# A change to a kernel

A Trainium2 kernel in raw Bass. Each change is traced through the code before it is run; then its result is given, and at the end why.

## The inputs

From the reference program:

~~~python
kernel_name = 'mk_conv_attn_hybrid_d2_conv_nhwc128_r4_824e5c'
~~~

The reference program's inputs, by name, type and shape:

~~~text
x: float32 [16, 16, 16, 32]
L0_conv_w_qkv: float32 [32, 384]
L0_conv_w_out: float32 [128, 32]
L0_conv_b_out: float32 [32]
L0_conv_g_ln: float32 [32]
L0_conv_b_ln: float32 [32]
L1_attn_Wq: float32 [32, 32]
L1_attn_Wk: float32 [32, 32]
L1_attn_Wv: float32 [32, 32]
L1_ffn_W: float32 [32, 32]
L1_ffn_V: float32 [32, 32]
L1_ffn_gamma: float32 [32]
L1_ffn_beta: float32 [32]
~~~

## The kernel

This version passes the check below. Parts that the changes do not touch are left out, as marked.

~~~python
from contextlib import ExitStack
import numpy as np
import concourse.bass as bass
from concourse import mybir
ALU = mybir.AluOpType
ACT = mybir.ActivationFunctionType
F32 = mybir.dt.float32
BF16 = mybir.dt.bfloat16
I32 = mybir.dt.int32
AX_X = mybir.AxisListType.X
P = 128
def conv_attn_rnn(nc, x, w_qkv, w_out, b_out, g_ln, b_ln, w_q, w_k, w_v, w_ffn, v_ffn, gamma, beta, out):
    B, HH, WW, C = x.shape
    T = HH * WW
    G = P // C
    R = B // G
    HALVES = T // P
    HEADS = w_out.shape[0] // C
    TW = HALVES * P
    TB = G * HALVES
    ATTN_SCALE = float(C) ** -0.5
    MASKED = -1e30
    EPS = 1e-5
    assert (P, G, R, HALVES, HEADS) == (128, 4, 4, 2, 4)
    STRIDE = 4
    CHUNKS = T // STRIDE
    WARM = 12
    LEAD = -(-WARM // STRIDE)
    STEPS = WARM + STRIDE
    CHAINS = 2
    RPC = R // CHAINS
    AGREE = 2.0 ** -20
    EARLY = (6, 2, 2, 1)
    KA = (2, 1, 2, 1)
    MID = (3, 3)
    TAIL = (15, 3, 0, 8, 11)
    with ExitStack() as ctx:
        def sb(name, shape, dt=F32):
            return ctx.enter_context(nc.sbuf_tensor(name, shape, dt))
        def sem(name):
            return ctx.enter_context(nc.semaphore(name))
        bank = [ctx.enter_context(nc.psum_tensor(f"bank{i}", [P, 512], F32)) for i in range(8)]
# ... lines 43 to 57 left out
        gam4 = small4[:, 5 * C:5 * C + 1]
        bet4 = small4[:, 5 * C + 1:5 * C + 2]
        small_bd = sb("small_bd", [P, 5, G, C])
        wvT_bd = sb("wvT_bd", [P, P])
# ... lines 62 to 82 left out
        gn_rs = sb("gn_rs", [P, R])
        xnT = sb("xnT", [P, R, TW])
        xnT_b = sb("xnT_b", [P, R, TW], BF16)
        xn1 = sb("xn1", [P, R, HALVES, G, C + 1])
        xb = sb("xb", [P, R, G * HALVES, C])
        qmax_b = sb("qmax_b", [P, R, HALVES, G, HEADS], BF16)
        kmax_b = sb("kmax_b", [P, R, G], BF16)
        qshift = sb("qshift", [P, R, P], BF16)
        kshift = sb("kshift", [P, R, P], BF16)
        eqk = sb("eqk", [P, R, G, 512])
        gram = sb("gram", [C + 1, R, G * P])
        ksum_r = sb("ksum_r", [P, R, G])
        ctxo = sb("ctxo", [P, R, G, P + HEADS])
        qsum_r = sb("qsum_r", [P, R, G, HALVES * HEADS])
        z4 = sb("z4", [P, R, G * HALVES, HEADS * C])
        z = sb("z", [P, R, G * HALVES, C])
        zg = sb("zg", [P, R, G * HALVES, C])
        sq = sb("sq", [P, 2, R, G * HALVES, C])
        ln_sum = sb("ln_sum", [P, 3, R, G * HALVES])
        ln_mean = sb("ln_mean", [P, 3, R, G * HALVES])
        ln_ve = sb("ln_ve", [P, 3, R, G * HALVES])
        ln_rs = sb("ln_rs", [P, 3, R, G * HALVES])
        ln_sd = sb("ln_sd", [P, R, G * HALVES])
        t1 = sb("t1", [P, R, G * HALVES, C])
        tc = sb("tc", [P, 2, R, G * HALVES, C])
        tn = sb("tn", [P, 2, R, HALVES, G, C])
        tnT = sb("tnT", [P, R, TW])
        tnT_b = sb("tnT_b", [P, R, TW], BF16)
        uT = sb("uT", [P, R, TW])
        uT_b = sb("uT_b", [P, R, TW], BF16)
        v1 = sb("v1", [P, R, HALVES, G, 2 * C])
        smax_b = sb("smax_b", [P, R, HALVES, G], BF16)
        sshift = sb("sshift", [P, R, P], BF16)
        probsT = eqk[:, :, :, 0:3 * P]
        pvT = z4[:].rearrange("p r k c -> p r (k c)")[:, :, 0:2 * TW].rearrange("p r (b t) -> p r b t", b=2)
        psum_r = sb("psum_r", [P, R, G * HALVES])
        attn = sb("attn", [P, R, G * HALVES, C])
        t2 = sb("t2", [P, R, G * HALVES, C])
        tn2T = sb("tn2T", [P, R, TW])
        wxT = sb("wxT", [P, R, TW])
        bn_stats = sb("bn_stats", [P, R, 6])
        bn_mv = sb("bn_mv", [P, 2])
        bn_tot = sb("bn_tot", [P, 2])
        bn_sc = sb("bn_sc", [P, 8])
        wxn = sb("wxn", [P, STRIDE, R, CHUNKS])
        ys = sb("ys", [P, R, CHUNKS, STRIDE])
        warm = sb("warm", [P, WARM, R, CHUNKS])
        out_tok = sb("out_tok", [P, R, G, HALVES, C])
        diff = sb("diff", [P, R, CHUNKS - 1])
        worst = sb("worst", [P, 2])
        again = sb("again", [1, 1], I32)
        state = sb("state", [P, R, STRIDE])
        s_x = [sem(f"s_x{r}") for r in range(R)]
        s_wraw = sem("s_wraw")
        s_wsmall = sem("s_wsmall")
        s_rep = sem("s_rep")
        s_wqk4 = sem("s_wqk4")
        s_small4 = sem("s_small4")
        s_wout = sem("s_wout")
        s_lnp = sem("s_lnp")
        s_ident = sem("s_ident")
        s_idle = sem("s_idle")
        s_rows = sem("s_rows")
        s_const = sem("s_const")
        s_pool = sem("s_pool")
        s_dve = sem("s_dve")
        s_xT = sem("s_xT")
        s_gnve = sem("s_gnve")
        s_gnrs = sem("s_gnrs")
        s_xnT = sem("s_xnT")
        s_xnTb = sem("s_xnTb")
        s_xnk = sem("s_xnk")
        s_xn1 = sem("s_xn1")
        s_xb = sem("s_xb")
        s_wqkb = sem("s_wqkb")
        s_wprep = sem("s_wprep")
        s_wpe = sem("s_wpe")
        s_wev = sem("s_wev")
        s_maxA = sem("s_maxA")
        s_redA = sem("s_redA")
        s_negA = sem("s_negA")
        s_shA = sem("s_shA")
        s_qk = sem("s_qk")
        s_expA = sem("s_expA")
        s_gram = sem("s_gram")
        s_gramS = sem("s_gramS")
        s_ctx = sem("s_ctx")
        s_ctxS = sem("s_ctxS")
        s_out = sem("s_out")
        s_z4 = sem("s_z4")
        s_z = sem("s_z")
        s_t1 = sem("s_t1")
        s_sqin = [sem(f"s_sqin{n}") for n in range(3)]
        s_sq = [sem(f"s_sq{n}") for n in range(3)]
        s_ve = [sem(f"s_ve{n}") for n in range(3)]
        s_rs = [sem(f"s_rs{n}") for n in range(3)]
        s_sd = sem("s_sd")
        s_tn = [sem(f"s_tn{n}") for n in range(2)]
        s_T = sem("s_T")
        s_tnT = sem("s_tnT")
        s_tnTb = sem("s_tnTb")
        s_u = sem("s_u")
        s_uT = sem("s_uT")
        s_uTb = sem("s_uTb")
        s_v1 = sem("s_v1")
        s_maxB = sem("s_maxB")
        s_redB = sem("s_redB")
        s_negB = sem("s_negB")
        s_shB = sem("s_shB")
        s_st = sem("s_st")
        s_expB = sem("s_expB")
        s_pv = sem("s_pv")
        s_pvT = sem("s_pvT")
        s_pvk = sem("s_pvk")
        s_attn = sem("s_attn")
        s_T2 = sem("s_T2")
        s_tn2T = sem("s_tn2T")
        s_wx = sem("s_wx")
        s_wxS = sem("s_wxS")
        s_bnin = sem("s_bnin")
        s_bnp = sem("s_bnp")
        s_bnve = sem("s_bnve")
        s_bnrs = sem("s_bnrs")
        s_wxn = sem("s_wxn")
        s_zero = sem("s_zero")
        s_pre = [sem(f"s_pre{c}") for c in range(CHAINS)]
        s_y = [sem(f"s_y{c}") for c in range(CHAINS)]
        s_yT = sem("s_yT")
        s_fin = sem("s_fin")
        s_stored = sem("s_stored")
        s_worst = sem("s_worst")
        s_votes = sem("s_votes")
        s_flag = sem("s_flag")
        s_mm = sem("s_mm")
        s_state = sem("s_state")
        s_kept = sem("s_kept")
        def place(s):
            at = (s - WARM) // STRIDE
            return (s - WARM) % STRIDE, at, max(0, -at)
        def step_by_step(engine):
            engine.wait_ge(s_flag, 1)
            return engine.If(engine.value_load(again[0:1, 0:1], min_val=0, max_val=P) > 0)
        xbank = [bank[4], bank[5], bank[6], bank[5]]
        assert R == 4
        tbank = [bank[4], bank[5], bank[5], bank[5]]
        vbank = [bank[7], bank[7], bank[7], bank[5]]
        wbank = [bank[4], bank[4], bank[4], bank[7]]
        def neg_banks(r):
            return (bank[7], bank[7]) if r == 0 else (bank[5], bank[5])
        block = ctx.enter_context(nc.Block())
        @block.sync
        def _(sp):
            def load(r):
                for h in range(HALVES):
                    sp.dma_start(x_tok[:, h, r],
                                 x.rearrange("b (h q) w c -> h (q w) b c", h=HALVES)[h, :, G * r:G * (r + 1)])\
                        .then_inc(s_x[r], 16)
            load(0)
            sp.dma_start(w_raw[:, 0:3 * P], w_qkv).then_inc(s_wraw, 16)
            load(1)
            load(2)
            sp.dma_start(wout_sb[:], w_out).then_inc(s_wout, 16)
            sp.dma_start(brow[C:C + 1, :], b_out.rearrange("(a c) -> a c", a=1)).then_inc(s_wout, 16)
# ... lines 246 to 253 left out
            def store(time):
                for r in range(R):
                    sp.wait_ge(s_fin, time * R + r + 1)
                    sp.dma_start(out.rearrange("b (h q) w c -> (q w) (b h) c", h=HALVES)[:, TB * r:TB * (r + 1)],
                                 out_tok[:, r].rearrange("p g h c -> p (g h) c")).then_inc(s_stored, 16)
# ... lines 259 to 264 left out
        def _(pool):
            count = [0]
            def link(ins):
                count[0] += 1
                ins.then_inc(s_pool, 1)
                pool.wait_ge(s_pool, count[0])
            def select(t, op, fill, base, pattern, mult=1):
                return pool.affine_select(out=t, in_=t, compare_op=op, fill=fill, base=base,
                                          pattern=pattern, channel_multiplier=mult)
            link(pool.memset(ident[:], 0.0))
            select(ident[:], ALU.not_equal, 1.0, 0, [[-1, P]]).then_inc(s_ident, 1)
# ... lines 276 to 279 left out
            def gn(r):
                pool.wait_ge(s_gnve, r + 1)
                pool.tensor_tensor(gn_rs[:, r:r + 1], gn_ve[:, r:r + 1], halfneg[:, 0:1], ALU.pow).then_inc(s_gnrs, 1)
            def gn_cast(r):
                pool.wait_ge(s_xnT, r + 1)
                pool.tensor_copy(xnT_b[:, r], xnT[:, r]).then_inc(s_xnTb, 1)
# ... lines 286 to 299 left out
            for r in range(R):
                pool.wait_ge(s_x[r], 16 * HALVES)
                pool.tensor_tensor(xb[:, r].rearrange("p (h g) c -> p h g c", h=HALVES), x_tok[:, :, r],
                                   bln_bc[:, None, None, :].broadcast_to([P, HALVES, G, C]), ALU.add).then_inc(s_xb, 1)
            link(pool.memset(sel8[:], 0.0))
            link(select(sel8[:], ALU.not_equal, 1.0, 0, [[-1, 8], [0, P]]))
# ... lines 306 to 313 left out
            def heads(r):
                pool.wait_ge(s_z4, G * (r + 1))
                link(pool.tensor_tensor(z4[:, r, :, 0:2 * C], z4[:, r, :, 0:2 * C], z4[:, r, :, 2 * C:4 * C], ALU.add))
                pool.tensor_tensor(z[:, r], z4[:, r, :, 0:C], z4[:, r, :, C:2 * C], ALU.add).then_inc(s_z, 1)
                pool.wait_ge(s_z, r + 1)
                link(pool.tensor_tensor(zg[:, r], z[:, r], gln_bc[:, None, :].broadcast_to([P, 8, C]), ALU.mult))
            def power(n, r):
                pool.wait_ge(s_ve[n], r + 1)
                pool.tensor_tensor(ln_rs[:, n, r], ln_ve[:, n, r], halfneg[:], ALU.pow).then_inc(s_rs[n], 1)
                if n == 0:
                    pool.wait_ge(s_rs[0], r + 1)
                    link(pool.tensor_tensor(zg[:, r], zg[:, r],
                                            ln_rs[:, 0, r][:, :, None].broadcast_to([P, G * HALVES, C]), ALU.mult))
                    pool.tensor_tensor(t1[:, r], zg[:, r], xb[:, r], ALU.add).then_inc(s_t1, 1)
            heads(0)
            pool.wait_ge(s_xb, R)
# ... lines 330 to 340 left out
            for r in range(2):
                power(2, r)
            pool.wait_ge(s_bnve, 1)
            pool.tensor_tensor(bn_sc[:, 1:2], bn_sc[:, 0:1], halfneg[:, 0:1], ALU.pow).then_inc(s_bnrs, 1)
            pool.memset(state[:, :, 0:STRIDE - 1], 0.0).then_inc(s_kept, 1)
            with step_by_step(pool):
                with pool.Fori(0, CHUNKS) as j:
                    pool.wait_ge(s_state, (j + 1) * STRIDE + 1)
                    pool.tensor_copy(ys[:, :, bass.ds(j, 1), :], state[:, :, None, :]).then_inc(s_kept, 1)
        @block.scalar
        def _(act):
            def evac(dst, src, ready, n, done):
                act.wait_ge(ready, n)
                act.copy(dst, src).then_inc(done, 1)
            evac(wqk4[:], bank[0][:, 0:2 * P], s_rep, 1, s_wqk4)
            def xn1_out(r):
                evac(xn1[:, r, :, :, 0:C], xbank[r][:, 0:256].rearrange("p (h g c) -> p h g c", h=2, g=G),
                     s_xnk, r + 1, s_xn1)
            def exp_a(r):
                for g in range(G):
                    act.wait_ge(s_qk, r * G + g + 1)
                    act.activation(eqk[:, r, g], bank[g][:], ACT.Exp).then_inc(s_expA, 1)
            def square(n, src, r):
                act.wait_ge(s_sqin[n], r + 1)
                act.activation(sq[:, n % 2, r], src[:, r], ACT.Square).then_inc(s_sq[n], 1)
            def square_z(r):
                act.wait_ge(s_z, r + 1)
                act.activation(sq[:, 0, r], z[:, r], ACT.Square).then_inc(s_sq[0], 1)
            def gram_out(r):
                evac(gram[:, r], bank[4][0:C + 1, :], s_gram, r + 1, s_gramS)
            def turned(r):
                evac(tnT[:, r], tbank[r][:, 0:TW], s_T, r + 1, s_tnT)
                evac(tnT_b[:, r], tbank[r][:, 0:TW], s_T, r + 1, s_tnTb)
            def projected(r):
                evac(uT_b[:, r], bank[6][:, 0:TW], s_u, r + 1, s_uTb)
                evac(uT[:, r], bank[6][:, 0:TW], s_u, r + 1, s_uT)
                evac(v1[:, r, :, :, 0:C], bank[6][:, 256:512].rearrange("p (h g c) -> p h g c", h=2, g=G),
                     s_u, r + 1, s_v1)
            def values_out(r):
                evac(pvT[:, r], vbank[r][:].rearrange("p (b t) -> p b t", b=2), s_pv, 2 * (r + 1), s_pvT)
            def exp_b(r):
                for g in range(G):
                    act.wait_ge(s_st, r * G + g + 1)
                    act.activation(probsT[:, r, g], bank[g][:, 0:3 * P], ACT.Exp).then_inc(s_expB, 1)
            def turned_2(r):
                evac(tn2T[:, r], wbank[r][:, 0:TW], s_T2, r + 1, s_tn2T)
            def ffn_out(r):
                evac(wxT[:, r], wbank[r][:, 0:TW], s_wx, r + 1, s_wxS)
            def deviation(r):
                act.wait_ge(s_ve[2], r + 1)
                act.activation(ln_sd[:, r], ln_ve[:, 2, r], ACT.Sqrt).then_inc(s_sd, 1)
            def square_1(r):
                square(1, tc[:, 0], r)
            def square_2(r):
                square(2, tc[:, 1], r)
            for r in range(3):
                xn1_out(r)
            exp_a(0)
            xn1_out(3)
            evac(small4[:], bank[7][:, 0:5 * C + 2], s_rep, 2, s_small4)
            gram_out(0)
            for r in range(1, R):
                exp_a(r)
                if r == R - 1:
                    turned(0)
                if r >= 2:
                    square_z(r - 2)
                if r == R - 1:
                    projected(0)
                gram_out(r)
                if r >= 2:
                    square_1(r - 2)
            square_z(2)
            exp_b(0)
            turned(1)
            projected(1)
            square_1(2)
            square_z(3)
            turned(2)
            exp_b(1)
            projected(2)
            square_1(3)
            values_out(0)
            turned(3)
            square_2(0)
            exp_b(2)
            projected(3)
            values_out(1)
            turned_2(0)
            ffn_out(0)
            square_2(1)
            exp_b(3)
            values_out(2)
            act.activation(table_in[:], ones_f[:], ACT.Sqrt)
            values_out(3)
            turned_2(1)
            ffn_out(1)
            square_2(2)
            deviation(2)
            square_2(3)
            turned_2(2)
            deviation(3)
            ffn_out(2)
            turned_2(3)
            ffn_out(3)
            act.activation(table_in[:], halfneg[:, 0:1], ACT.Sigmoid)
            for s in range(STEPS):
                m, at, j0 = place(s)
                for c in range(CHAINS):
                    rr = slice(c * RPC, (c + 1) * RPC)
                    dst = warm[:, s, rr, j0:] if s < WARM else ys[:, rr, :, s - WARM]
                    if s == 0:
                        if c == 0:
                            act.wait_ge(s_rows, 2)
                        act.wait_ge(s_wxn, 1)
                        src = wxn[:, m, rr, 0:CHUNKS - j0]
                    else:
                        act.wait_ge(s_pre[c], s)
                        src = bank[2 * c + s % 2][:, 0:RPC * CHUNKS].rearrange("p (r j) -> p r j", r=RPC)[:, :, j0:]
                    act.activation(dst, src, ACT.Sigmoid).then_inc(s_y[c], 1)
            with step_by_step(act):
                with act.Fori(0, CHUNKS) as j:
                    act.wait_ge(s_kept, j + 1)
                    for m in range(STRIDE):
                        act.wait_ge(s_mm, j * STRIDE + (m + 1))
                        act.activation(state[:, :, m], bank[m % 4][:, 0:R], ACT.Sigmoid).then_inc(s_state, 1)
        @block.vector
        def _(dve):
            count = [0]
            def link(ins):
                count[0] += 1
                ins.then_inc(s_dve, 1)
                dve.wait_ge(s_dve, count[0])
            dve.memset(idle_b[:], 1.0).then_inc(s_idle, 1)
            dve.memset(qshift[:], 0.0)
            dve.memset(kshift[:], 0.0)
            dve.memset(sshift[:], 0.0)
            dve.memset(ones_f[:], 1.0)
            dve.memset(xn1[:, :, :, :, C:], 1.0)
            dve.memset(proj[:], 0.0).then_inc(s_rows, 1)
            dve.wait_ge(s_rows, 1)
            dve.wait_ge(s_ident, 1)
            dve.tensor_copy(ident_b[:], ident[:])
            link(dve.tensor_scalar(negid_b[:], ident[:], -1.0, None, ALU.mult))
            def gn_stats_of(r):
                dve.wait_ge(s_xT, r + 1)
                link(dve.bn_stats(gn_stats[:, r], xbank[r][:, 0:TW]))
                link(dve.bn_aggr(gn_mv[:, r], gn_stats[:, r]))
                dve.tensor_scalar(gn_ve[:, r:r + 1], gn_mv[:, r, 1:2], EPS, None, ALU.add).then_inc(s_gnve, 1)
            def gn_apply(r):
                dve.wait_ge(s_gnrs, r + 1)
                dve.tensor_scalar(xnT[:, r], xbank[r][:, 0:TW], gn_mv[:, r, 0:1], gn_rs[:, r:r + 1],
                                  ALU.subtract, ALU.mult).then_inc(s_xnT, 1)
            def weights_1():
                dve.wait_ge(s_const, 2)
                dve.wait_ge(s_wout, 32)
                for b in range(G):
                    dve.tensor_copy(ctxo[:, b, :, P:P + HEADS],
                                    blockmask[:, :, 0:1].rearrange("p h o -> p o h").broadcast_to([P, G, HEADS]))
                link(dve.tensor_reduce(wout_sum[:], wout_sb[:], AX_X, ALU.add))
                link(dve.tensor_scalar(wout_sum[:], wout_sum[:], 1.0 / C, None, ALU.mult))
                link(dve.tensor_scalar(wout_c[:], wout_sb[:], wout_sum[:, 0:1], ATTN_SCALE, ALU.subtract, ALU.mult))
                dve.tensor_tensor(wout_bd[:], wout_c[:, None, :].broadcast_to([P, HEADS, C]), blockmask[:],
                                  ALU.mult).then_inc(s_wprep, 1)
                link(dve.tensor_reduce(bsum[C:C + 1, :], brow[C:C + 1, :], AX_X, ALU.add))
                link(dve.tensor_scalar(bsum[C:C + 1, :], bsum[C:C + 1, :], 1.0 / C, None, ALU.mult))
                dve.tensor_scalar(proj[C:C + 1, 0:C], brow[C:C + 1, :], bsum[C:C + 1, 0:1], None, ALU.subtract)
                dve.memset(proj[C:C + 1, P:P + 1], 1.0)
            def weights_2():
                dve.wait_ge(s_wpe, 1)
                dve.tensor_copy(wv_t[:], bank[7][:, 0:C]).then_inc(s_wev, 1)
            def weights_3():
                dve.wait_ge(s_wpe, 2)
                dve.tensor_copy(proj[0:C, 0:P], bank[7][0:C, 0:P]).then_inc(s_wev, 1)
            def weights_4():
                dve.wait_ge(s_small4, 1)
                dve.tensor_tensor(small_bd[:], small4[:, 0:5 * C].rearrange("p (n c) -> p n c", n=5)[:, :, None, :]
                                  .broadcast_to([P, 5, G, C]), blockmask[:, None].broadcast_to([P, 5, G, C]),
                                  ALU.mult).then_inc(s_wprep, 1)
            def weights_5():
                dve.wait_ge(s_wpe, 3)
                dve.tensor_scalar(score_bd[:], bank[7][:, 0:P], ATTN_SCALE, None, ALU.mult)
                dve.tensor_copy(wvT_bd[:], bank[7][:, P:2 * P])
                dve.tensor_copy(wT_bd[:], bank[7][:, 2 * P:3 * P])
                dve.tensor_copy(vT_bd[:], bank[7][:, 3 * P:4 * P]).then_inc(s_wev, 1)
                dve.memset(v1[:, :, :, :, C + 1:], 0.0)
                dve.memset(v1[:, :, :, :, C:C + 1], 1.0)
                dve.memset(warm[:, :, :, 0:LEAD], 0.0).then_inc(s_rows, 1)
            def max_a(r):
                for g in range(G):
                    dve.wait_ge(s_maxA, r * G + g + 1)
                    dve.tensor_reduce(qmax_b[:, r, :, g, :],
                                      bank[g][:, 0:256].rearrange("p (h e d) -> p h e d", h=2, d=C), AX_X, ALU.max)
                    dve.tensor_reduce(kmax_b[:, r, g:g + 1], bank[g][:, 256:512], AX_X, ALU.max).then_inc(s_redA, 1)
            def shift_a(r):
                dve.wait_ge(s_negA, r + 1)
                dve.tensor_copy(qshift[0:32, r], neg_banks(r)[0][0:32, 384:])
                dve.tensor_copy(kshift[0:G, r], neg_banks(r)[1][0:G, 256:384]).then_inc(s_shA, 1)
            def contexts(r):
                m = [bank[5 + half][:, 0:272].rearrange("p (g n) -> p g n", g=2) for half in range(2)]
                for half in range(2):
                    dve.wait_ge(s_ctx, 2 * r + half + 1)
                    ins = dve.reciprocal(ksum_r[:, r, 2 * half:2 * half + 2], m[half][:, :, P])
                link(ins)
                for g in range(G):
                    ins = dve.scalar_tensor_tensor(
                        out=ctxo[:, r, g, 0:P], in0=m[g // 2][:, g % 2, 0:P], scalar=ksum_r[:, r, g:g + 1],
                        in1=blockmask[:].rearrange("p h c -> p (h c)"), op0=ALU.mult, op1=ALU.mult)
                    if g % 2:
                        ins.then_inc(s_ctxS, 1)
            def heads(r, gs):
                for g in gs:
                    dve.wait_ge(s_out, r * G + g + 1)
                    o = bank[(7, 4)[g % 2]][:, 0:264].rearrange("p (h n) -> p h n", h=2)
                    rq = qsum_r[:, r, g].rearrange("p (h e) -> p h e", h=2)
                    link(dve.reciprocal(rq, o[:, :, P:P + HEADS]))
                    dve.tensor_tensor(z4[:, r].rearrange("p (h g) (e c) -> p g h e c", h=2, e=HEADS)[:, g],
                                      o[:, :, 0:P].rearrange("p h (e c) -> p h e c", e=HEADS),
                                      rq[:, :, :, None].broadcast_to([P, 2, HEADS, C]), ALU.mult).then_inc(s_z4, 1)
            def bc(t):
                return t[:, :, None].broadcast_to([P, G * HALVES, C])
            def variance(n, r):
                dve.wait_ge(s_sq[n], r + 1)
                link(dve.tensor_reduce(ln_sum[:, n, r], sq[:, n % 2, r], AX_X, ALU.add))
                dve.tensor_scalar(ln_ve[:, n, r], ln_sum[:, n, r], 1.0 / C, EPS, ALU.mult, ALU.add).then_inc(s_ve[n], 1)
            def center(n, src, r):
                link(dve.tensor_reduce(ln_mean[:, n, r], src[:, r], AX_X, ALU.add))
                link(dve.tensor_scalar(ln_mean[:, n, r], ln_mean[:, n, r], 1.0 / C, None, ALU.mult))
                dve.tensor_tensor(tc[:, n - 1, r], src[:, r], bc(ln_mean[:, n, r]), ALU.subtract).then_inc(s_sqin[n], 1)
            def normalize(n, r):
                if n == 2 and r >= 2:
                    dve.wait_ge(s_sd, r - 1)
                    link(dve.reciprocal(ln_rs[:, n, r], ln_sd[:, r]))
                else:
                    dve.wait_ge(s_rs[n], r + 1)
                dve.tensor_tensor(tn[:, n - 1, r].rearrange("p h g c -> p (h g) c"), tc[:, n - 1, r],
                                  bc(ln_rs[:, n, r]), ALU.mult).then_inc(s_tn[n - 1], 1)
            def gain(r):
                dve.wait_ge(s_t1, r + 1)
                center(1, t1, r)
            def max_b(r):
                for g in range(G):
                    dve.wait_ge(s_maxB, r * G + g + 1)
                    dve.tensor_reduce(smax_b[:, r, 0, g:g + 1], bank[g][:, 0:P], AX_X, ALU.max)
                    dve.tensor_reduce(smax_b[:, r, 1, g:g + 1], bank[g][:, P:3 * P], AX_X, ALU.max).then_inc(s_redB, 1)
            def shift_b(r):
                dve.wait_ge(s_negB, r + 1)
                dve.tensor_copy(sshift[0:8, r], bank[5][0:8, 0:P]).then_inc(s_shB, 1)
            def attend(r):
                dve.wait_ge(s_pvk, r + 1)
                pv = vbank[r][:].rearrange("p (k n) -> p k n", n=2 * C)
                link(dve.reciprocal(psum_r[:, r], pv[:, :, C]))
                dve.tensor_tensor(attn[:, r], pv[:, :, 0:C], bc(psum_r[:, r]), ALU.mult).then_inc(s_attn, 1)
            def add_attention(r):
                dve.wait_ge(s_attn, r + 1)
                link(dve.tensor_tensor(t2[:, r], attn[:, r], t1[:, r], ALU.add))
                center(2, t2, r)
            def wx_stats(r):
                dve.wait_ge(s_wxS, r + 1)
                link(dve.bn_stats(bn_stats[:, r], wxT[:, r]))
            gn_stats_of(0)
            dve.wait_ge(s_wqk4, 1)
            dve.tensor_copy(wqk4_b[:], wqk4[:]).then_inc(s_wqkb, 1)
            gn_apply(0)
            dve.wait_ge(s_xnT, 1)
            dve.tensor_copy(xnT_b[:, 0], xnT[:, 0]).then_inc(s_xnTb, 1)
            gn_stats_of(1)
            gn_apply(1)
            gn_stats_of(2)
            max_a(0)
            weights_2()
            gn_apply(2)
            shift_a(0)
            gn_stats_of(3)
            weights_1()
            gn_apply(3)
            weights_3()
            for r in range(R):
                if r == 3:
                    normalize(1, 0)
                if r >= 1:
                    contexts(r - 1)
                if r == 2:
                    variance(0, 0)
                if r + 1 < R:
                    max_a(r + 1)
                if r == 0:
                    weights_4()
                if r >= 1:
                    heads(r - 1, (0,))
                if r + 1 < R:
                    shift_a(r + 1)
                if r == 0:
                    weights_5()
                if r == 2:
                    gain(0)
                if r >= 1:
                    heads(r - 1, (1,))
                if r == 2:
                    variance(1, 0)
                if r == 3:
                    variance(0, 1)
# ... lines 643 to 645 left out
                    heads(r - 1, (3,))
            max_b(0)
            gain(1)
            shift_b(0)
            variance(1, 1)
            variance(0, 2)
            contexts(3)
            normalize(1, 1)
            heads(3, range(G))
            gain(2)
            max_b(1)
            variance(1, 2)
            shift_b(1)
            normalize(1, 2)
            variance(0, 3)
            gain(3)
            variance(1, 3)
            max_b(2)
            normalize(1, 3)
            attend(0)
            shift_b(2)
            add_attention(0)
            variance(2, 0)
            normalize(2, 0)
            max_b(3)
            attend(1)
            shift_b(3)
            add_attention(1)
            wx_stats(0)
            variance(2, 1)
            normalize(2, 1)
            attend(2)
            add_attention(2)
            attend(3)
            variance(2, 2)
            add_attention(3)
            normalize(2, 2)
            variance(2, 3)
            wx_stats(1)
            normalize(2, 3)
            wx_stats(2)
            wx_stats(3)
            link(dve.bn_aggr(bn_mv[:], bn_stats[:].rearrange("p r n -> p (r n)")))
            dve.scalar_tensor_tensor(out=bn_mv[:, 1:2], in0=bn_mv[:, 0:1], scalar=bn_mv[:, 0:1], in1=bn_mv[:, 1:2],
                                     op0=ALU.mult, op1=ALU.add).then_inc(s_bnin, 1)
            dve.wait_ge(s_bnp, 1)
            dve.tensor_scalar(bn_sc[:, 2:3], bank[6][:, 0:1], -1.0, None, ALU.mult)
            link(dve.tensor_copy(bn_tot[:], bank[6][:, 0:2]))
            link(dve.scalar_tensor_tensor(out=bn_sc[:, 3:4], in0=bn_tot[:, 0:1], scalar=bn_sc[:, 2:3],
                                          in1=bn_tot[:, 1:2], op0=ALU.mult, op1=ALU.add))
            dve.tensor_scalar(bn_sc[:, 0:1], bn_sc[:, 3:4], EPS, None, ALU.add).then_inc(s_bnve, 1)
            dve.wait_ge(s_bnrs, 1)
            link(dve.tensor_tensor(bn_sc[:, 4:5], bn_sc[:, 1:2], gam4, ALU.mult))
            link(dve.scalar_tensor_tensor(out=bn_sc[:, 6:7], in0=bn_sc[:, 4:5], scalar=bn_sc[:, 2:3], in1=bet4,
                                          op0=ALU.mult, op1=ALU.add))
            for s in range(STRIDE):
                m = place(s)[0]
                dve.tensor_scalar(wxn[:, m], wxT[:].rearrange("p r (j m) -> p m r j", m=STRIDE)[:, m],
                                  bn_sc[:, 4:5], bn_sc[:, 6:7], ALU.mult, ALU.add).then_inc(s_wxn, 1)
            def residual(time):
                for r in range(R):
                    dve.wait_ge(s_yT, time * R + r + 1)
                    dve.tensor_tensor(
                        out_tok[:, r].rearrange("p g h c -> p h g c"),
                        bank[4 + r][:, 0:TW].rearrange("p (h g c) -> p h g c", h=HALVES, g=G),
                        t2[:, r].rearrange("p (h g) c -> p h g c", h=HALVES), ALU.add).then_inc(s_fin, 1)
            dve.memset(state[:, :, STRIDE - 1:], 0.0).then_inc(s_state, 1)
            residual(0)
            link(dve.tensor_tensor(diff[:], warm[:, WARM - 1, :, 1:], ys[:, :, 0:CHUNKS - 1, STRIDE - 1], ALU.subtract))
            link(dve.tensor_tensor(diff[:], diff[:], diff[:], ALU.mult))
            link(dve.tensor_reduce(worst[:, 0:1], diff[:].rearrange("p r j -> p (r j)"), AX_X, ALU.max))
            dve.tensor_scalar(worst[:, 1:2], worst[:, 0:1], AGREE ** 2, None, ALU.is_gt).then_inc(s_worst, 1)
            dve.wait_ge(s_votes, 1)
            dve.tensor_copy(again[:], bank[0][0:1, 0:1]).then_inc(s_flag, 1)
            with step_by_step(dve):
                dve.wait_ge(s_stored, 16 * R)
                residual(1)
        @block.tensor
        def _(pe):
            def rows(t, g):
                return t[C * g:C * (g + 1)]
            def keep_awake(n, blocks=4, at=7):
                for _ in range(n):
                    pe.matmul(bank[at][:, 0:blocks * P], idle_b[:, 0:P], idle_b[:, 0:blocks * P],
                              start=True, stop=True)
            rep = rep_id[:].rearrange("p g c -> p (g c)")
            def x_in(r):
                pe.wait_ge(s_x[r], 16 * HALVES)
                if r == 3:
                    pe.wait_ge(s_xn1, 2)
                for h in range(HALVES):
                    ins = pe.transpose(xbank[r][:, h * P:(h + 1) * P], x_tok[:, h, r].rearrange("p g c -> p (g c)"),
                                       ident[:])
                ins.then_inc(s_xT, 1)
            def x_back(r):
                pe.wait_ge(s_xnT, r + 1)
                for h in range(HALVES):
                    ins = pe.transpose(xbank[r][:, h * P:(h + 1) * P], xnT[:, r, h * P:(h + 1) * P], ident[:])
                ins.then_inc(s_xnk, 1)
            def value_weights():
                pe.transpose(bank[7][:, 0:C], w_raw[:, 2 * P:3 * P], ident[0:C, 0:C]).then_inc(s_wpe, 1)
            def projection():
                pe.wait_ge(s_wev, 1)
                pe.wait_ge(s_wprep, 1)
                pe.matmul(bank[7][0:C, 0:P], wv_t[:], wout_bd[:].rearrange("p h c -> p (h c)"),
                          start=True, stop=True).then_inc(s_wpe, 1)
            def small_rows():
                pe.wait_ge(s_wsmall, 16 * 7)
                pe.wait_ge(s_wev, 2)
                pe.matmul(bank[7][:, 0:5 * C + 2], rep, w_raw[:, 3 * P:], start=True, stop=True).then_inc(s_rep, 1)
            def small_blocks():
                pe.wait_ge(s_wprep, 2)
                bd = [small_bd[:, n].rearrange("p g c -> p (g c)") for n in range(5)]
                pe.matmul(bank[7][:, 0:P], bd[0], bd[1], start=True, stop=True)
                for n in range(3):
                    ins = pe.transpose(bank[7][:, (n + 1) * P:(n + 2) * P], bd[2 + n], ident[:])
                ins.then_inc(s_wpe, 1)
# ... lines 763 to 775 left out
            def neg_a(r):
                if r == 0:
                    pe.wait_ge(s_wev, 1)
                if r == 1:
                    pe.wait_ge(s_xn1, R)
                pe.wait_ge(s_redA, G * (r + 1))
                pe.matmul(neg_banks(r)[0][0:32, 384:], qmax_b[:, r].rearrange("p h g e -> p (h g e)"), negid_b[:],
                          start=True, stop=True)
                pe.matmul(neg_banks(r)[1][0:G, 256:384], kmax_b[:, r], negid_b[:], start=True, stop=True).then_inc(s_negA, 1)
            def queries(r):
                for g in range(G):
                    if r == 0 and g % 2 == 0:
                        pe.wait_ge(s_xn1, 1)
                        keep_awake(KA[0], at=4)
                    if r == 1 and g % 2 == 0:
                        pe.wait_ge(s_xn1, 3)
                        keep_awake(KA[1], at=6)
                    pe.wait_ge(s_redA, r * G + g + 1)
                    pe.matmul(bank[g][:, 0:256], rows(wqk4, g)[:, 0:P], rows(xnT, g)[:, r, :],
                              start=True, stop=True)
            def keys(r, h):
                if r + h <= 1:
                    keep_awake(KA[2 + r], at=(4, 6)[r])
                for g in range(G):
                    pe.matmul(bank[g][:, 256 + h * P:256 + (h + 1) * P], rows(xnT, g)[:, r, h * P:(h + 1) * P],
                              rows(wqk4, g)[:, P:2 * P], start=False, stop=True, skip_group_check=True)
            def shifts_a(r):
                pe.wait_ge(s_shA, r + 1)
                if r == 0:
                    pe.wait_ge(s_const, 1)
                for g in range(G):
                    for h in range(HALVES):
                        pe.matmul(bank[g][:, h * P:(h + 1) * P], sel32[:, h * G + g, :], qshift[:, r],
                                  start=False, stop=True, skip_group_check=True)
                    for h in range(HALVES):
                        ins = pe.matmul(bank[g][:, 256 + h * P:256 + (h + 1) * P], sel4[:, g, :], kshift[:, r],
                                        start=False, stop=True, skip_group_check=True)
                    ins.then_inc(s_qk, 1)
# ... lines 814 to 826 left out
            def contexts(r):
                pe.wait_ge(s_gramS, r + 1)
                if r == 0:
                    pe.wait_ge(s_wev, 2)
                for g in range(G):
                    ins = pe.matmul(bank[5 + g // 2][:, 136 * (g % 2):136 * (g % 2) + P + 1],
                                    gram[:, r, g * P:(g + 1) * P], proj[:], start=True, stop=True)
                    if g % 2:
                        ins.then_inc(s_ctx, 1)
# ... lines 836 to 861 left out
            def project(r):
                if r:
                    pe.wait_ge(s_v1, r)
                else:
                    pe.wait_ge(s_ctxS, 6)
                pe.wait_ge(s_tnT, r + 1)
                pe.matmul(bank[6][:, 0:TW], score_bd[:], tnT[:, r], start=True, stop=True)
                for h in range(HALVES):
                    ins = pe.matmul(bank[6][:, 256 + h * P:256 + (h + 1) * P], tnT[:, r, h * P:(h + 1) * P],
                                    wvT_bd[:], start=True, stop=True)
                ins.then_inc(s_u, 1)
            def max_b(r):
# ... lines 874 to 877 left out
                if r:
                    pe.wait_ge(s_expB, r * G)
                else:
                    pe.wait_ge(s_expA, R * G)
                for h in range(HALVES):
# ... lines 883 to 891 left out
            def neg_b(r):
                pe.wait_ge(s_redB, G * (r + 1))
                if r:
                    pe.wait_ge(s_tnTb, r + 1)
                pe.matmul(bank[5][0:8, 0:P], smax_b[:, r].rearrange("p h g -> p (h g)"), negid_b[:],
                          start=True, stop=True).then_inc(s_negB, 1)
            def scores(r, ks):
                if ks == 0:
                    pe.wait_ge(s_uT, r + 1)
                for g in range(G):
                    pe.wait_ge(s_redB, r * G + g + 1)
                    pe.matmul(bank[g][:, 256 * ks:256 * ks + TW - ks * P], rows(tnT, g)[:, r, ks * P:(ks + 1) * P],
                              rows(uT, g)[:, r, ks * P:TW], start=(ks == 0), stop=True,
                              skip_group_check=(ks == 1))
            def masks(r):
                for g in range(G):
                    for ks in range(HALVES):
                        pe.matmul(bank[g][:, 256 * ks:256 * ks + P], ident_b[:], mask_st[:],
                                  start=False, stop=True, skip_group_check=True)
            def shifts_b(r):
                pe.wait_ge(s_shB, r + 1)
                for g in range(G):
                    for ks in range(HALVES):
                        for qs in range(ks, HALVES):
                            at = 256 * ks + (qs - ks) * P
                            ins = pe.matmul(bank[g][:, at:at + P], sel8[:, qs * G + g, :], sshift[:, r],
                                            start=False, stop=True, skip_group_check=True)
                    ins.then_inc(s_st, 1)
            def values(r, b):
                if r == 0:
                    pe.wait_ge(s_z4, G * R)
                elif r < 3:
                    pe.wait_ge(s_attn, r)
                else:
                    pe.wait_ge(s_shB, R)
                pe.wait_ge(s_v1, r + 1)
                for g in (2 * b, 2 * b + 1):
                    pe.wait_ge(s_expB, r * G + g + 1)
                    for ks in range(HALVES):
                        ins = pe.matmul(vbank[r][64 * (g % 2):64 * (g % 2) + 64, b * TW + ks * P:(b + 1) * TW],
                                        v1[:, r, ks, g, :], probsT[:, r, g, 256 * ks:TW + ks * P],
                                        start=(ks == 0), stop=(ks == 1))
                ins.then_inc(s_pv, 1)
            def values_back(r):
                pe.wait_ge(s_pvT, r + 1)
                for h in range(HALVES):
                    for b in range(2):
                        ins = pe.transpose(vbank[r][:, (2 * h + b) * P:(2 * h + b + 1) * P],
                                           pvT[:, r, b, h * P:(h + 1) * P], ident[:])
                ins.then_inc(s_pvk, 1)
            def turn_2(r):
                pe.wait_ge(s_tn[1], r + 1)
                if r == 3:
                    pe.wait_ge(s_attn, 3)
                elif r:
                    pe.wait_ge(s_wxS, r)
                for h in range(HALVES):
                    ins = pe.transpose(wbank[r][:, h * P:(h + 1) * P], tn[:, 1, r, h].rearrange("p g c -> p (g c)"),
                                       ident[:])
                ins.then_inc(s_T2, 1)
            def ffn(r):
                pe.wait_ge(s_tn2T, r + 1)
                pe.matmul(wbank[r][:, 0:TW], wT_bd[:], tn2T[:, r], start=True, stop=True).then_inc(s_wx, 1)
            pe.wait_ge(s_idle, 1)
            keep_awake(EARLY[0])
# ... lines 957 to 978 left out
            for r in range(R):
                if r >= 1:
                    contexts(r - 1)
                if r + 1 < R:
# ... lines 983 to 986 left out
                    grams(r)
                    outs(r - 1, (0,) if r else ())
                    queries(r + 1)
                    neg_a(r + 1)
                    outs(r - 1, (1,) if r else ())
                    keys(r + 1, 0)
                    outs(r - 1, (2,) if r else ())
                    if r == 0:
                        small_blocks()
                    keys(r + 1, 1)
                    outs(r - 1, (3,) if r else ())
                    shifts_a(r + 1)
                else:
                    turn(0)
                    outs(r - 1, (0,))
# ... lines 1002 to 1016 left out
            for r in range(R):
                if r == 0:
                    turn(1)
                    outs(3, (2, 3))
                else:
                    values(r - 1, 0)
                if r == 0:
# ... lines 1024 to 1028 left out
                    pe.wait_ge(s_expB, G)
                    keep_awake(MID[1], at=3)
                if r >= 1:
                    values(r - 1, 1)
                if r + 1 < R:
                    max_b(r + 1)
                if r == 2:
                    turn_2(0)
                if r == 3:
                    values(3, 0)
                if r >= 1:
                    values_back(r - 1)
                if r == 2:
                    ffn(0)
                if r + 1 < R:
                    scores(r + 1, 0)
                    neg_b(r + 1)
                    scores(r + 1, 1)
                    if r + 2 < R:
                        turn(r + 2)
                    masks(r + 1)
                    shifts_b(r + 1)
            values(3, 1)
            turn_2(1)
            values_back(3)
            ffn(1)
            keep_awake(TAIL[0], at=3)
            for r in range(2, R):
                turn_2(r)
                keep_awake(TAIL[1], at=3)
                ffn(r)
                keep_awake(TAIL[2 + r - 2], at=3)
            pe.wait_ge(s_bnin, 1)
            pe.matmul(bank[6][:, 0:2], groupavg[:].rearrange("p g c -> p (g c)"), bn_mv[:],
                      start=True, stop=True).then_inc(s_bnp, 1)
            keep_awake(TAIL[4], at=3)
            def part(c, s):
                return bank[2 * c + s % 2][:, 0:RPC * CHUNKS].rearrange("p (r j) -> p r j", r=RPC)
            def inputs(c, s):
                m, at, j0 = place(s)
                if s >= 3:
                    pe.wait_ge(s_y[c], s - 1)
                if s < STRIDE:
                    pe.wait_ge(s_wxn, s + 1)
                pe.matmul(part(c, s)[:, :, j0:], ident[:], wxn[:, m, c * RPC:(c + 1) * RPC, j0 + at:CHUNKS + at],
                          start=True, stop=False)
            for c in range(CHAINS):
                inputs(c, 1)
            for s in range(1, STEPS):
                j0 = place(s)[2]
                for c in range(CHAINS):
                    rr = slice(c * RPC, (c + 1) * RPC)
                    src = warm[:, s - 1, rr, j0:] if s <= WARM else ys[:, rr, :, s - 1 - WARM]
                    pe.wait_ge(s_y[c], s)
                    pe.matmul(part(c, s)[:, :, j0:], vT_bd[:], src, start=False, stop=True).then_inc(s_pre[c], 1)
                    if s + 1 < STEPS:
                        inputs(c, s + 1)
            def back(time):
                for r in range(R):
                    if time:
                        pe.wait_ge(s_fin, R)
                    else:
                        pe.wait_ge(s_y[r // RPC], STEPS)
                    for h in range(HALVES):
                        js = slice(h * CHUNKS // 2, (h + 1) * CHUNKS // 2)
                        ins = pe.transpose(bank[4 + r][:, h * P:(h + 1) * P],
                                           ys[:, r, js].rearrange("p j m -> p (j m)"), ident[:])
                    ins.then_inc(s_yT, 1)
            back(0)
            pe.wait_ge(s_worst, 1)
            pe.matmul(bank[0][0:1, 0:1], worst[:, 1:2], ones_f[:], start=True, stop=True).then_inc(s_votes, 1)
            with step_by_step(pe):
                with pe.Fori(0, CHUNKS) as j:
                    for m in range(STRIDE):
                        pe.matmul(bank[m % 4][:, 0:R], ident[:], wxn[:, m, :, bass.ds(j, 1)], start=True, stop=False)
                        pe.wait_ge(s_state, j * STRIDE + (m + 1))
                        pe.matmul(bank[m % 4][:, 0:R], vT_bd[:], state[:, :, (m + STRIDE - 1) % STRIDE],
                                  start=False, stop=True).then_inc(s_mm, 1)
                pe.wait_ge(s_kept, CHUNKS + 1)
                back(1)
_INS = ["x", "L0_conv_w_qkv", "L0_conv_w_out", "L0_conv_b_out", "L0_conv_g_ln", "L0_conv_b_ln", "L1_attn_Wq",
        "L1_attn_Wk", "L1_attn_Wv", "L1_ffn_W", "L1_ffn_V", "L1_ffn_gamma", "L1_ffn_beta"]
def kernel(**inputs):
    import concourse.bacc as _bacc
    from concourse.bass_utils import run_bass_kernel_spmd as _run
    nc = _bacc.Bacc("TRN2", target_bir_lowering=False, num_devices=1)
    arrays, args = {}, []
    for name in _INS:
        a = np.ascontiguousarray(inputs[name])
        arrays[f"in_{name}_dram"] = a
        args.append(nc.dram_tensor(f"in_{name}_dram", a.shape, mybir.dt.from_np(a.dtype), kind="ExternalInput").ap())
    shape = np.asarray(inputs["x"]).shape
    args.append(nc.dram_tensor("out_0_dram", shape, F32, kind="ExternalOutput").ap())
# ... lines 1122 to 1125 left out
~~~

## The check

Each version is built for the chip and then run in the instruction-level simulator with its race detector on. The run must end, and the outputs must be finite and agree with the reference within bounds. A version can fail by a data race, a semaphore race, a deadlock, NaN or inf, wrong values, a read of memory that it has not written, or a refusal by the build. The simulator fills memory that was never written with NaN and refuses most reads of bytes that still belong to an earlier tile.

## Change 1, to the kernel above

~~~diff
--- before.py
+++ after.py
@@ -122,7 +122,6 @@
         wxT = sb("wxT", [P, R, TW])
         bn_stats = sb("bn_stats", [P, R, 6])
         bn_mv = sb("bn_mv", [P, 2])
-        bn_tot = sb("bn_tot", [P, 2])
         bn_sc = sb("bn_sc", [P, 8])
         wxn = sb("wxn", [P, STRIDE, R, CHUNKS])
         ys = sb("ys", [P, R, CHUNKS, STRIDE])
@@ -199,7 +198,9 @@
         s_tn2T = sem("s_tn2T")
         s_wx = sem("s_wx")
         s_wxS = sem("s_wxS")
+        s_bnst = sem("s_bnst")
         s_bnin = sem("s_bnin")
+        s_bnsc = sem("s_bnsc")
         s_bnp = sem("s_bnp")
         s_bnve = sem("s_bnve")
         s_bnrs = sem("s_bnrs")
@@ -385,6 +386,8 @@
             def turned_2(r):
                 evac(tn2T[:, r], wbank[r][:, 0:TW], s_T2, r + 1, s_tn2T)
             def ffn_out(r):
+                if r == R - 1:
+                    act.wait_ge(s_bnst, R)
                 evac(wxT[:, r], wbank[r][:, 0:TW], s_wx, r + 1, s_wxS)
             def deviation(r):
                 act.wait_ge(s_ve[2], r + 1)
@@ -438,8 +441,8 @@
             square_2(2)
             deviation(2)
             square_2(3)
+            deviation(3)
             turned_2(2)
-            deviation(3)
             ffn_out(2)
             turned_2(3)
             ffn_out(3)
@@ -452,8 +455,10 @@
                     if s == 0:
                         if c == 0:
                             act.wait_ge(s_rows, 2)
-                        act.wait_ge(s_wxn, 1)
-                        src = wxn[:, m, rr, 0:CHUNKS - j0]
+                        act.wait_ge(s_bnsc, 1)
+                        act.activation(dst, wxT[:, rr].rearrange("p r (j m) -> p m r j", m=STRIDE)[:, m, :, 0:CHUNKS - j0],
+                                       ACT.Sigmoid, bias=bn_sc[:, 6:7], scale=bn_sc[:, 4:5]).then_inc(s_y[c], 1)
+                        continue
                     else:
                         act.wait_ge(s_pre[c], s)
                         src = bank[2 * c + s % 2][:, 0:RPC * CHUNKS].rearrange("p (r j) -> p r j", r=RPC)[:, :, j0:]
@@ -596,8 +601,8 @@
                 link(dve.tensor_tensor(t2[:, r], attn[:, r], t1[:, r], ALU.add))
                 center(2, t2, r)
             def wx_stats(r):
-                dve.wait_ge(s_wxS, r + 1)
-                link(dve.bn_stats(bn_stats[:, r], wxT[:, r]))
+                dve.wait_ge(s_wx if r == R - 1 else s_wxS, r + 1)
+                dve.bn_stats(bn_stats[:, r], wbank[r][:, 0:TW] if r == R - 1 else wxT[:, r]).then_inc(s_bnst, 1)
             gn_stats_of(0)
             dve.wait_ge(s_wqk4, 1)
             dve.tensor_copy(wqk4_b[:], wqk4[:]).then_inc(s_wqkb, 1)
@@ -685,20 +690,21 @@
             normalize(2, 3)
             wx_stats(2)
             wx_stats(3)
+            dve.wait_ge(s_bnst, R)
             link(dve.bn_aggr(bn_mv[:], bn_stats[:].rearrange("p r n -> p (r n)")))
             dve.scalar_tensor_tensor(out=bn_mv[:, 1:2], in0=bn_mv[:, 0:1], scalar=bn_mv[:, 0:1], in1=bn_mv[:, 1:2],
                                      op0=ALU.mult, op1=ALU.add).then_inc(s_bnin, 1)
             dve.wait_ge(s_bnp, 1)
             dve.tensor_scalar(bn_sc[:, 2:3], bank[6][:, 0:1], -1.0, None, ALU.mult)
-            link(dve.tensor_copy(bn_tot[:], bank[6][:, 0:2]))
-            link(dve.scalar_tensor_tensor(out=bn_sc[:, 3:4], in0=bn_tot[:, 0:1], scalar=bn_sc[:, 2:3],
-                                          in1=bn_tot[:, 1:2], op0=ALU.mult, op1=ALU.add))
-            dve.tensor_scalar(bn_sc[:, 0:1], bn_sc[:, 3:4], EPS, None, ALU.add).then_inc(s_bnve, 1)
+            link(dve.tensor_scalar(bn_sc[:, 3:4], bank[6][:, 1:2], EPS, None, ALU.add))
+            dve.scalar_tensor_tensor(out=bn_sc[:, 0:1], in0=bank[6][:, 0:1], scalar=bn_sc[:, 2:3],
+                                     in1=bn_sc[:, 3:4], op0=ALU.mult, op1=ALU.add).then_inc(s_bnve, 1)
             dve.wait_ge(s_bnrs, 1)
             link(dve.tensor_tensor(bn_sc[:, 4:5], bn_sc[:, 1:2], gam4, ALU.mult))
-            link(dve.scalar_tensor_tensor(out=bn_sc[:, 6:7], in0=bn_sc[:, 4:5], scalar=bn_sc[:, 2:3], in1=bet4,
-                                          op0=ALU.mult, op1=ALU.add))
-            for s in range(STRIDE):
+            dve.scalar_tensor_tensor(out=bn_sc[:, 6:7], in0=bn_sc[:, 4:5], scalar=bn_sc[:, 2:3], in1=bet4,
+                                     op0=ALU.mult, op1=ALU.add).then_inc(s_bnsc, 1)
+            dve.wait_ge(s_bnsc, 1)
+            for s in range(1, STRIDE + 1):
                 m = place(s)[0]
                 dve.tensor_scalar(wxn[:, m], wxT[:].rearrange("p r (j m) -> p m r j", m=STRIDE)[:, m],
                                   bn_sc[:, 4:5], bn_sc[:, 6:7], ALU.mult, ALU.add).then_inc(s_wxn, 1)
@@ -1068,8 +1074,8 @@
                 m, at, j0 = place(s)
                 if s >= 3:
                     pe.wait_ge(s_y[c], s - 1)
-                if s < STRIDE:
-                    pe.wait_ge(s_wxn, s + 1)
+                if s <= STRIDE:
+                    pe.wait_ge(s_wxn, s)
                 pe.matmul(part(c, s)[:, :, j0:], ident[:], wxn[:, m, c * RPC:(c + 1) * RPC, j0 + at:CHUNKS + at],
                           start=True, stop=False)
             for c in range(CHAINS):
~~~

### Trace

1. The diff, hunk by hunk.
 - `bn_tot` is removed from SBUF.
 - Semaphores `s_bnst` and `s_bnsc` are added.
 - `ffn_out(3)` on ScalarE first waits for `s_bnst` at R = 4.
 - `deviation(3)` moves ahead of `turned_2(2)`.
 - Scan step 0 reads `wxT` with `bias=bn_sc[:, 6:7]` and `scale=bn_sc[:, 4:5]` after `s_bnsc`, in place of `wxn` after `s_wxn`.
 - `wx_stats(3)` waits for `s_wx` and reads `bank[7]`. All four calls increment `s_bnst` instead of linking.
 - `s_bnst` at 4 is waited for before `bn_aggr`; the variance is computed straight from `bank[6]`; `s_bnsc` replaces a link; the `wxn` loop runs over s = 1..4.
 - TensorE waits for `s_wxn` at s when s <= 4.

2. Removed name. `bn_tot` was written and read only in the two removed DVE lines. No printed line still uses it.

3. Does the moved `deviation(3)` form a cycle? It waits for `s_ve[2]` at 4, which is `variance(2, 3)`. VectorE reaches that through `attend(3)`, `variance(2, 2)`, `add_attention(3)`, `normalize(2, 2)`. `attend(3)` needs `s_pvk` at 4. TensorE gives it in `values_back(3)`, behind `turn_2(1)`, which needs `s_wxS` at 1, and `s_pvT` at 4. ScalarE has already issued `ffn_out(0)` and `values_out(3)`. `normalize(2, 2)` needs `s_sd` at 1, from the earlier `deviation(2)`. `variance(2, 3)` needs `s_sq[2]` at 4, from `square_2(3)`, also earlier. Nothing there needs `turned_2(2)`; `wx_stats(1)` comes after `variance(2, 3)` and needs `ffn_out(1)`, issued earlier. No cycle.

4. Does `ffn_out(3)` waiting for `s_bnst` at 4 hang? VectorE runs `wx_stats(2)` after `s_wxS` at 3 (`ffn_out(2)`, earlier on ScalarE), then `wx_stats(3)` after `s_wx` at 4. TensorE's `ffn(3)` needs `s_tn2T` at 4, from `turned_2(3)`, which precedes `ffn_out(3)`. So `s_bnst` reaches 4 and ScalarE goes on.

5. Bank 7 at `wx_stats(3)`. `wbank[3]` is `bank[7]`. TensorE writes columns 0:256, `s_wx` becomes 4, VectorE reads, `s_bnst` becomes 4, ScalarE reads. The Trainium skill's PSUM page makes even two readers on different engines a collision, and this wait separates them. `keep_awake` there uses bank 3. The next writer of bank 7 is `back(0)` at r = 3, behind `s_y[1]` at 16, whose increments follow `ffn_out(3)` on ScalarE. `bn_stats` from PSUM with 256 columns has the same operands as `gn_stats_of`.

6. Statistics arithmetic. `bn_sc[:, 2:3]` = -mean, and `bn_sc[:, 3:4]` = E2 + EPS, linked. The last instruction gives mean * (-mean) + E2 + EPS, which is the old value. It has one PSUM tensor (`in0`); scalar and `in1` are in SBUF. The -mean write has no increment of its own, but the linked instruction follows it on the strict FIFO VectorE queue and its completion is waited for. Pool reads `bn_sc[:, 0:1]` after `s_bnve`. All closed.

7. The `wxn` indices. `place(1..4)` gives m = 1, 2, 3, 0, so increment k of `s_wxn` covers step k. `inputs(c, 1)` waits for 1 and reads m = 1; `inputs(c, 2)` waits for 2, m = 2; `inputs(c, 4)` waits for 4, m = 0. From s = 5 the queue has already passed a wait at 4, up to s = 15. Later scan steps and the fallback loop are covered.

8. Step 0 on ScalarE. `place(0)` is m = 0, at = -3, j0 = 3. With CHUNKS = 64 the destination is `[P, 2, 61]`, and the source `wxT[:, rr]` rearranged, m = 0, columns 0:61, has the same shape. `bn_sc[:, 4:5]` was linked before the instruction whose completion gives `s_bnsc`. Bias and scale as `[P, 1]` pointers are legal for ScalarE. The formula sigmoid(scale * x + bias) equals the old two-stage result.

9. Who orders `wxT[:, 3]` for its readers? It is written only by `evac(wxT[:, r], wbank[r][:, 0:TW], s_wx, r + 1, s_wxS)` at r = 3, which raises `s_wxS` to 4. Earlier, `dve.wait_ge(s_wxS, r + 1)` at r = 3 waited for exactly that. Now the line is `dve.wait_ge(s_wx if r == R - 1 else s_wxS, r + 1)`: VectorE waits for `s_wxS` at 1, 2, 3 and then for `s_wx` at 4. The matmul gives that last value, not the copy.

10. Could another wait supply the edge? Besides the `link` waits on `s_dve`, raised by VectorE itself, the wxn loop is preceded on VectorE, after `s_wx` at 4, by these waits:
 - `s_bnst` at 4: raised by VectorE itself, and it is what releases the ScalarE copy, so the copy starts only after it.
 - `s_bnp`: TensorE after `s_bnin`; its only `s_wxS` waits are `turn_2(1)` at 1 and `turn_2(2)` at 2, as `turn_2(3)` waits for `s_attn`.
 - `s_bnrs`: Pool after `s_bnve`, itself from VectorE.
 - `s_bnsc`: VectorE itself.
 None follows the fourth copy. The `wxn` instruction for s = 1 reads `wxT` for all four r, including r = 3, while nothing orders it after ScalarE's write. The copy is likely done first in time, since the VectorE, TensorE and Pool round trip is long, but duration is no ordering.

11. The same write also feeds step 0 of chain 1 on ScalarE (`rr` = 2:4). `s_bnsc` does not cover it either, so that read rests on queue order alone. The Trainium skill's VectorE page reports a stale ScalarE accumulator used as the next `scale`, so queue order is weak evidence. Both readers lack the same wait.

12. Left-out lines: the Pool lines before `power(2, r)` and the bodies of `grams`, `outs`, `turn`, `max_a`, `max_b` are not printed in full. The verdict rests on the printed waits after `s_bnst` reaches 4, and no unprinted line stands between them and the `wxn` loop.

13. Weighing. Deadlock, indices, arithmetic and bank 7 close. The open fault is the VectorE read of `wxT[:, 3]` against ScalarE's `ffn_out(3)` write, unordered on every schedule. Values would probably come out right in simulated time, so the forecast is that the race detector reports it first.

Verdict before the run: it fails with a data race (chance of passing: 6 in 100).

### Result

The version failed with a data race.

~~~text
RaceCondition: Single-core race (core 0)
READ(wxT) without proper synchronization with prior op WRITE(wxT) which is Activation instruction #89, but this READ is only synchronized with Activation instructions through #88.
Prior Instruction I-473 : ACT TensorCopy wait:S[s_wx]>=4 out=[dt.float32@wxT_set+768:[[1024, 128], [1, 256]]] in=[dt.float32@bank7_set:[[512, 128], [1, 256]]]  update:S[s_wxS]++1
Current Instruction I-1042 : DVE TensorScalarPtr wait:S[s_bnsc]>=1 out=[dt.float32@wxn_set+256:[[1024, 128], [1, 256]]] in=[dt.float32@wxT_set+1:[[1024, 128], [4, 256]], dt.float32@bn_sc_set+4:[[8, 128], [1, 1]], dt.float32@bn_sc_set+6:[[8, 128], [1, 1]]] op0=AluOpType.mult reverse0=False op1=AluOpType.add reverse1=False apply_transpose=False is_tensor_scalar_addr=False is_scalar_tensor_tensor=False is_tensor_tensor_scan=False negate_second_output=False  update:S[s_wxn]++1
~~~

## Trying a fix

Steps 9 and 10 found it: the DVE read I-1042 of `wxT` waits only for `s_bnsc`, while ACT #89 (I-473), raising `s_wxS` to 4, stays uncovered past #88. `s_wxS` at R is needed before the loop, and likewise at step 11's ScalarE read.

~~~diff
--- before.py
+++ after.py
@@ -457,4 +457,5 @@
                             act.wait_ge(s_rows, 2)
                         act.wait_ge(s_bnsc, 1)
+                        act.wait_ge(s_wxS, R)
                         act.activation(dst, wxT[:, rr].rearrange("p r (j m) -> p m r j", m=STRIDE)[:, m, :, 0:CHUNKS - j0],
                                        ACT.Sigmoid, bias=bn_sc[:, 6:7], scale=bn_sc[:, 4:5]).then_inc(s_y[c], 1)
@@ -705,4 +706,5 @@
                                      op0=ALU.mult, op1=ALU.add).then_inc(s_bnsc, 1)
             dve.wait_ge(s_bnsc, 1)
+            dve.wait_ge(s_wxS, R)
             for s in range(1, STRIDE + 1):
                 m = place(s)[0]
~~~

Both readers of `wxT[:, 3]` now follow completion of the fourth copy. R = 4 is the final count of `s_wxS`, so no later increment disturbs either wait. The copy depends only on `s_bnst` and `s_wx` at 4, both reached before these waits, so no cycle arises. No space is added. The remaining risk is a second fault that the first race hid, in the statistics or the scan, but the printed waits cover those. Chance of passing: 91 in 100.

The patched version passed the check.

The run confirms that the two waits clear the reported race, and the check finds no second fault; the patched version was not run on a chip. The patch cures the fault. It gives up only a start of the `wxn` loop or of step 0 before the fourth copy completes; all of the change stays. The ScalarE wait was not run alone, so its need is not proven. The printed code shows no other place to mend.

## Why change 1 failed

The rule comes from the message, and the code bears it out: a read of `wxT` on another engine needs a wait that is ordered, directly or through other waits, after the write of those bytes. A wait for the producer of the copy's source does not supply it. Before the change, VectorE's wait for `s_wxS` at 4 in `wx_stats(3)` also protected the `wxn` loop.

The architecture page calls unsynchronised concurrent access a real hazard, so the missing edge exists on a chip too. The copy has the whole normalisation round trip in which to finish; whether a stale read would occur is not run.

The trace in hindsight. Steps 9 and 10 decided it, and both hold. The recount gives R = 4, CHUNKS = 64, STEPS = 16, j0 = 3 and 61 columns, as the trace has them. Step 12 named only some of the left-out lines: declarations and parts of the TensorE program are left out too. The verdict does not rest on them, as the left-out TensorE lines stand before `ffn(3)` and the left-out Pool lines before `power(2, r)`. A wait for the fourth copy there would block what that copy needs. Step 11's second doubt, the ScalarE read in step 0, is not in the message. The patched version adds a wait there, so it does not have that gap, but whether the checker would have objected to it is not run. Step 13's remark that values would probably come out right is also not run.

To carry over. When a reader is moved from an SBUF copy to its PSUM source and its wait moves from the copy's semaphore to the producer's, check every later read of the copy on that engine, and every read on another engine that was ordered through it: the removed wait may have been the only one that ordered them.
